# A change to a kernel

A Trainium2 kernel in raw Bass. Each change is traced through the code before it is run; then its result is given, and at the end why.

## The inputs

From the reference program:

~~~python
kernel_name = 'mk_decoder_postln_d1_seqx_r4_8337d4'
~~~

The reference program's inputs, by name, type and shape:

~~~text
x: float32 [16, 256, 256]
ctx_1024: float32 [16, 256, 256]
L0_attn_Wk: float32 [256, 256]
L0_attn_Wq: float32 [256, 256]
L0_attn_Wv: float32 [256, 256]
L0_attn_Wo: float32 [256, 256]
L0_attn_bo: float32 [256]
L0_attn_kln_g: float32 [16]
L0_attn_kln_b: float32 [16]
L0_attn_qln_g: float32 [16]
L0_attn_qln_b: float32 [16]
L0_xattn_Wq: float32 [256, 256]
L0_xattn_bq: float32 [256]
L0_xattn_Wk: float32 [256, 256]
L0_xattn_bk: float32 [256]
L0_xattn_Wv: float32 [256, 256]
L0_xattn_bv: float32 [256]
L0_xattn_Wo: float32 [256, 256]
L0_xattn_bo: float32 [256]
L0_ffn_router_w: float32 [8, 256]
L0_ffn_w1: float32 [8, 512, 256]
L0_ffn_b1: float32 [8, 512]
L0_ffn_w2: float32 [8, 256, 512]
L0_ffn_b2: float32 [8, 256]
~~~

## The kernel

This version passes the check below. Parts that the changes do not touch are left out, as marked.

~~~python
from contextlib import ExitStack
import numpy as np
import concourse.bass as bass
from concourse import mybir
F32 = mybir.dt.float32
BF16 = mybir.dt.bfloat16
I32 = mybir.dt.int32
U32 = mybir.dt.uint32
ALU = mybir.AluOpType
ACT = mybir.ActivationFunctionType
AX = mybir.AxisListType
P = 128
B, T, E, H = 16, 256, 256, 16
D = E // H
NT = T // P
KC = E // P
N = B * T
NE, F, TOPK = 8, 512, 2
FC = F // P
EPS = 1e-5
GRP = 4
NG = H // GRP
NU = NG * NT
SLOTS = ((0, 0), (0, 1), (1, 0), (1, 1), (0, 2), (2, 0))
ROWS = len(SLOTS) * D
MASKED = -1e30
MAGIC = 0x5F3759DF - 2 ** 31
REGION = N + P
PADS = NE * REGION
ROW = 272
COL_CW, COL_ID = E, E + NE
TILES = (TOPK * N + NE * (P - 1)) // P + 1
TILES += TILES % 2
N_CST = 18
N_READY = 12
LNB = 4
class Signal:
    def __init__(self, sem, n, first=0):
        self.sem, self.n, self.first = sem, n, first
    def after(self, b, k=None):
        return (b - self.first) * self.n + (self.n if k is None else k)
    def begun(self, b, k=None):
        v = self.after(b, k)
        return not isinstance(v, int) or v > 0
    def counter(self, b):
        k = [0]
        def count():
            k[0] += 1
            return self.after(b, k[0])
        return count
class Paired:
    def __init__(self, sems, n):
        self.sems, self.n = sems, n
    def after(self, b, p):
        return (b - p) * (self.n // 2) + self.n
# ... lines 56 to 68 left out
def decoder_block(nc, x, xT, ctxT, wqk_self, wv_self, wo_self, wq_x, wk_x, wv_x, wo_x, bo_self, bo_x,
                  gains, shifts, bq_x, bk_x, bv_x, rope, router, w1, b1, w2, b2, consts, tables, out):
    x1_dram = nc.dram_tensor("x1_dram", (N, E), F32, kind="Internal").ap()
    acc_dram = nc.dram_tensor("acc_dram", (N + P, E), F32, kind="Internal").ap()
    xs_dram = nc.dram_tensor("xs_dram", (PADS + P, ROW), F32, kind="Internal").ap()
    part_dram = nc.dram_tensor("part_dram", (2, 3, 2, E, T), BF16, kind="Internal").ap()
    with ExitStack() as ctx:
        def sb(name, shape, dt=F32):
            return ctx.enter_context(nc.sbuf_tensor(name, shape, dt))
        def sem(name):
            return ctx.enter_context(nc.semaphore(name))
        def signal(name, n, first=0):
            return Signal(sem(name), n, first)
        def paired(name, n):
            return Paired([sem(f"{name}_{p}") for p in range(2)], n)
        def apart(eng):
            eng.sem_inc(passed, 1)
# ... lines 86 to 109 left out
        xin = sb("xin", [P, 2, KC, T])
# ... lines 111 to 121 left out
        vaug = mix[:, 0:2048].rearrange("p (a t h d) -> p a t h d", a=2, t=NT, h=H)
# ... lines 123 to 128 left out
        on = mix[:, 3072:3584].rearrange("p (t e) -> p t e", t=NT)
# ... lines 130 to 165 left out
        PS = ctx.enter_context(nc.psum_tensor("PS", [P, 4096], F32))
        S = [PS[:, 0:1024], PS[:, 1024:2048]]
        O = PS[:, 2048:3072]
        M0, M1 = PS[:, 3072:3584], PS[:, 3584:4096]
# ... lines 170 to 173 left out
        xin_in = paired("xin_in", 16)
# ... lines 175 to 177 left out
        v_pe, v_ready = signal("v_pe", 1), signal("v_ready", 1)
# ... lines 179 to 185 left out
        hi_ready, rest_ready = signal("hi_ready", NT), signal("rest_ready", NT)
# ... lines 187 to 190 left out
        maxT_pe, maxT_ready = signal("maxT_pe", 1), signal("maxT_ready", 1)
# ... lines 192 to 194 left out
        pv_pe = signal("pv_pe", NU)
# ... lines 196 to 200 left out
        y_link = signal("y_link", 5 + 2 + 11)
# ... lines 202 to 232 left out
        def groups16(ap):
            return ap[:].rearrange("p t (h d) -> p (t h) d", d=D)
        def bc(ap, n):
            return ap.unsqueeze(len(ap.shape)).to_broadcast(list(ap.shape) + [n])
        def heads4(ap):
            return ap[:].rearrange("p t (q h d) -> p (t q) h d", q=2, d=D)
        def per_head(table):
            a = table.rearrange("p t q d -> p (t q) d").unsqueeze(2)
            return a.to_broadcast([P, NT * 2, H, table.shape[3]])
        def keys_of(cross, t):
            return T if cross else (t + 1) * P
        def queries_of(cross, kt):
            return 0 if cross else kt * P
        TURN_AT = 5
        def routes_last(b, cross):
            return cross and not (isinstance(b, int) and b == B)
        def over(step, in_loop_pairs):
            step(0, False, None, False, 0)
            step(1, False, 0, False, 1)
            step(2, False, 1, False, 0)
            with in_loop_pairs(1, B // 2 - 1) as j:
                step(2 * j + 1, False, 2 * j, False, 1)
                step(2 * j + 2, False, 2 * j + 1, False, 0)
            step(B - 1, False, B - 2, False, 1)
            step(B, True, B - 1, False, 0)
            step(B + 1, True, B, True, 1)
            step(B + 2, True, B + 1, True, 0)
            with in_loop_pairs(B // 2 + 1, B - 1) as j:
                step(2 * j + 1, True, 2 * j, True, 1)
                step(2 * j + 2, True, 2 * j + 1, True, 0)
            step(2 * B - 1, True, 2 * B - 2, True, 1)
            step(None, True, 2 * B - 1, True, 0)
        def over_tiles(step, loop):
            step(0, None, 0)
            step(1, 0, 1)
            step(2, 1, 0)
            with loop(1, TILES // 2 - 1) as i:
                step(2 * i + 1, 2 * i, 1)
                step(2 * i + 2, 2 * i + 1, 0)
            step(TILES - 1, TILES - 2, 1)
            step(None, TILES - 1, 0)
        def over_ln(step, loop):
            step(0, 0)
            step(1, 1)
            with loop(1, N // P // LNB // 2) as i:
                step(2 * i, 0)
                step(2 * i + 1, 1)
        def expert_of(eng, j):
            return eng.value_load(tbli[0:1, 0, bass.ds(j, 1)], min_val=0, max_val=NE - 1)
        block = ctx.enter_context(nc.Block())
        @block.sync
        def _(sp):
            def load(b, cross, p):
                if v_pe.begun(b - 2):
                    sp.wait_ge(v_pe.sem, v_pe.after(b - 2))
                if qk_pe.begun(b - 2):
                    sp.wait_ge(qk_pe.sem, qk_pe.after(b - 2))
                src = (ctxT if cross else xT).rearrange("(c p) n -> p c n", p=P)
                s = b - B if cross else b
                apart(sp)
                sp.dma_start(xin[:, p], src[:, :, bass.ds(s * T, T)]).then_inc(xin_in.sems[p], 16)
                if xb_ready.begun(b - 2):
                    sp.wait_ge(xb_ready.sem, xb_ready.after(b - 2))
                apart(sp)
                if cross:
                    if x1T_pe.begun(b - 2):
                        sp.wait_ge(x1T_pe.sem, x1T_pe.after(b - 2))
                    sp.wait_ge(x1_out.sem, x1_out.after(s))
                nat = (x1_dram if cross else x).rearrange("(n p) e -> p n e", p=P)
                apart(sp)
                sp.dma_start(xnat[:, p], nat[:, bass.ds(s * NT, NT), :]).then_inc(xnat_in.sems[p], 16)
            n = 0
            for dst, src in ((cst, consts), (small, tables), (w_qk, wqk_self), (w_v, wv_self)):
                sp.dma_start(dst[:], src).then_inc(cst_in, 16)
                n += 1
            load(0, False, 0)
            for dst, src in ((gb[:, 0], gains), (gb[:, 1], shifts), (w_o[:], wo_self), (wx_q[:], wq_x),
                             (wx_k[:], wk_x), (wx_v[:], wv_x), (wx_o[:], wo_x), (bo[:, 0], bo_self),
# ... lines 311 to 314 left out
            assert n == N_CST
            def step(f, f_cross, b, b_cross, fp):
                last = isinstance(f, int) and f == 2 * B - 1
                if f is not None and not last:
                    nxt_cross = f_cross or (isinstance(f, int) and f == B - 1)
                    load(f + 1, nxt_cross, 1 - fp)
                if b is not None:
                    sp.wait_ge(maxT_ready.sem, maxT_ready.after(b))
                    sp.dma_start(qst[ROWS:ROWS + 1, 1 - fp], nmaxT[:]).then_inc(max_in.sem, 16)
                if f is not None:
                    sp.wait_ge(lo_ready.sem, lo_ready.after(f))
                    sp.wait_ge(mid_ready.sem, mid_ready.after(f))
# ... lines 327 to 333 left out
                    for s, parts in enumerate(SLOTS):
                        for q, stack in enumerate((qst, kst)):
                            sp.dma_start(stack[s * D:(s + 1) * D, fp],
                                         part_dram[fp, parts[q], q].rearrange("(h d) t -> d h t", d=D)
                                         ).then_inc(stack_in.sem, 16)
                if b is not None:
                    sp.wait_ge(xo_ready.sem, xo_ready.after(b))
                    apart(sp)
                    if b_cross:
                        dst = acc_dram[0:N, :].rearrange("(n p) e -> p n e", p=P)
                        sp.dma_start(dst[:, bass.ds((b - B) * NT, NT), :], pay[:, :, 0:E]
                                     ).then_inc(x2_out.sem, 16)
                    else:
                        dst = x1_dram.rearrange("(n p) e -> p n e", p=P)
                        sp.dma_start(dst[:, bass.ds(b * NT, NT), :], xo[:]).then_inc(x1_out.sem, 16)
# ... lines 349 to 359 left out
            def tile(f, b, fp):
                if f is None:
                    return
                apart(sp)
                first = sp.value_load(tbli[0:1, 1, bass.ds(f, 1)], min_val=0, max_val=PADS)
                if meta_ready.begun(f - 2):
                    sp.wait_ge(meta_ready.sem, meta_ready.after(f - 2))
                apart(sp)
                if xsT_pe.begun(f - 2):
                    sp.wait_ge(xsT_pe.sem, xsT_pe.after(f - 2))
                apart(sp)
                sp.dma_start(rows[:, fp, :], xs_dram[bass.ds(first, P), :]).then_inc(rows_in.sems[fp], 16)
            over_tiles(tile, sp.Fori)
            sp.wait_ge(added.sem, added.after(TILES - 1))
# ... lines 374 to 376 left out
            def load_ln(g, p):
                sp.dma_start(lnx[:, p], acc[bass.ds(g, 1)].rearrange("o p n e -> (o p) n e")
                             ).then_inc(ln_in.sems[p], 16)
            def store_ln(g, p):
                sp.wait_ge(ln_ready.sem, ln_ready.after(g))
                apart(sp)
                sp.dma_start(res[bass.ds(g, 1)].rearrange("o p n e -> (o p) n e"), lnx[:, p]
                             ).then_inc(ln_out.sem, 16)
# ... lines 385 to 395 left out
        @block.tensor
        def _(pe):
            pe.wait_ge(cst_in, 16 * N_CST)
            pe.wait_ge(cst_ready, N_READY)
            def turn_x1(f, fp):
                pe.wait_ge(xnat_in.sems[fp], xnat_in.after(f, fp))
                if onT_ready.begun(f - 2):
                    pe.wait_ge(onT_ready.sem, onT_ready.after(f - 2))
                if x1T_ready.begun(f - 1):
                    pe.wait_ge(x1T_ready.sem, x1T_ready.after(f - 1))
                for t in range(NT):
                    for c in range(KC):
                        o = (c * NT + t) * P
                        ins = pe.transpose(M0[:, o:o + P], xnat[:, fp, t, c * P:(c + 1) * P], ident[:])
                ins.then_inc(x1T_pe.sem, 1)
            def project_v(f, cross, fp):
                pe.wait_ge(xin_in.sems[fp], xin_in.after(f, fp))
                if hi_ready.begun(f - 1):
                    pe.wait_ge(hi_ready.sem, hi_ready.after(f - 1))
                if rest_ready.begun(f - 1):
                    pe.wait_ge(rest_ready.sem, rest_ready.after(f - 1))
                if y_link.begun(f - 2, 1):
                    pe.wait_ge(y_link.sem, y_link.after(f - 2, 1))
                w = wx_v if cross else w_v
                for t in range(NT):
                    for c in range(KC):
                        ins = pe.matmul(M1[:, t * E:(t + 1) * E], xin[:, fp, c, t * P:(t + 1) * P],
                                        w[:, c, :], start=(c == 0), stop=(c == KC - 1))
                ins.then_inc(v_pe.sem, 1)
            def project_qk(f, cross, fp, t):
                if t:
                    pe.wait_ge(qk_ready.sem, qk_ready.after(f, t))
                else:
                    if onT_ready.begun(f - 2):
                        pe.wait_ge(onT_ready.sem, onT_ready.after(f - 2))
                if cross:
                    pe.wait_ge(x1T_ready.sem, x1T_ready.after(f))
                    for w, a, o in ((wx_q, x1T[:], 0), (wx_k, xin[:, fp], E)):
                        for c in range(KC):
                            ins = pe.matmul(M0[:, o:o + E], a[:, c, t * P:(t + 1) * P], w[:, c, :],
                                            start=(c == 0), stop=(c == KC - 1))
                else:
                    for c in range(KC):
                        ins = pe.matmul(M0, xin[:, fp, c, t * P:(t + 1) * P], w_qk[:, c, :],
                                        start=(c == 0), stop=(c == KC - 1))
                ins.then_inc(qk_pe.sem, 1)
            def scores(b, cross, bp, u):
                t, g = divmod(u, NG)
                nk = keys_of(cross, t)
                if u == 0:
                    pe.wait_ge(stack_in.sem, stack_in.after(b))
                if u >= 2:
                    pe.wait_ge(max_ready.sem, max_ready.after(b, u - 1))
                else:
                    if exp_ready.begun(b - 1):
                        pe.wait_ge(exp_ready.sem, exp_ready.after(b - 1))
                for i in range(GRP):
                    h = GRP * g + i
                    o = S[u % 2][:, i * nk:(i + 1) * nk]
                    q = qst[0:ROWS, bp, h, t * P:(t + 1) * P]
                    if cross:
                        ins = pe.matmul(o, q, kst[0:ROWS, bp, h, 0:nk], start=True, stop=True)
                        continue
                    if t:
                        pe.matmul(o[:, 0:t * P], q, kst[0:ROWS, bp, h, 0:t * P], start=True, stop=True)
                    pe.matmul(o[:, t * P:nk], q, kst[0:ROWS, bp, h, t * P:nk], start=True, stop=False)
                    ins = pe.matmul(o[:, t * P:nk], identb[:], maskb[:], start=False, stop=True)
                ins.then_inc(scores_pe.sem, 1)
            def turn_max(b, has_front, f):
                pe.wait_ge(max_ready.sem, max_ready.after(b))
                if has_front:
                    pe.wait_ge(v_ready.sem, v_ready.after(f))
                else:
                    if y_link.begun(b - 1, 1):
                        pe.wait_ge(y_link.sem, y_link.after(b - 1, 1))
                if max_in.begun(b - 1):
                    pe.wait_ge(max_in.sem, max_in.after(b - 1))
                for t in range(NT):
                    ins = pe.transpose(M1[0:H, t * P:(t + 1) * P], nmax[:, t, :], ident[:])
                ins.then_inc(maxT_pe.sem, 1)
            def scores_T(b, cross, bp, u):
                g, kt = divmod(u, NT)
                q0 = queries_of(cross, kt)
                nq = T - q0
                if u == 0:
                    pe.wait_ge(max_in.sem, max_in.after(b))
                if u >= 2:
                    pe.wait_ge(exp_ready.sem, exp_ready.after(b, u - 1))
                for i in range(GRP):
                    h = GRP * g + i
                    ins = pe.matmul(S[u % 2][:, i * nq:(i + 1) * nq],
                                    kst[:, bp, h, kt * P:(kt + 1) * P], qst[:, bp, h, q0:T],
                                    start=True, stop=True)
                ins.then_inc(scoresT_pe.sem, 1)
            def weigh(b, cross, bp, u):
# ... lines 491 to 498 left out
                if cross:
                    pe.wait_ge(exp_ready.sem, exp_ready.after(b, u + 1))
                else:
                    pe.wait_ge(masked.sem, masked.after(b, u + 1))
                parts = ((0, T),) if cross else ((0, P), (P, T)) if kt == 0 else ((P, T),)
                for lo, hi in parts:
                    whole = not cross and hi == P
                    for i in range(GRP):
                        ins = pe.matmul(O[32 * i:32 * i + 32, g * T + lo:g * T + hi],
                                        vaug[:, bp, kt, GRP * g + i, :], pT[:, u % 3, i, lo - q0:hi - q0],
                                        start=(kt == 0), stop=(kt == NT - 1 or whole))
                ins.then_inc(pv_pe.sem, 1)
            def turn_qk(f, cross, b, has_back, t):
                if cross:
                    pe.wait_ge(rope_link.sem, rope_link.after(f))
                else:
                    pe.wait_ge(gain_link.sem, gain_link.after(f))
                M = (M0, M1)[t]
                if has_back and routes_last(b, cross):
                    if t == 0 and x2T_ready.begun(b - 1):
                        pe.wait_ge(x2T_ready.sem, x2T_ready.after(b - 1))
                    if t == 1 and rank_ready.begun(b - 1):
                        pe.wait_ge(rank_ready.sem, rank_ready.after(b - 1))
                if t == 0:
                    pe.wait_ge(qk_ready.sem, qk_ready.after(f))
                elif has_back:
                    pe.wait_ge(maxT_ready.sem, maxT_ready.after(b))
                else:
                    pe.wait_ge(v_ready.sem, v_ready.after(f))
                for j in range(4):
                    ins = pe.transpose(M[:, j * P:(j + 1) * P], qkn[:, t, j * P:(j + 1) * P], ident[:])
                ins.then_inc(turned.sem, 1)
            def turn_o(b, f, has_front):
                for t in range(NT):
                    M = (M0, M1)[t]
                    if has_front:
                        pe.wait_ge(rest_ready.sem, rest_ready.after(f, t + 1))
                        pe.wait_ge(hi_ready.sem, hi_ready.after(f, t + 1))
                    elif t == 0:
                        if x2T_ready.begun(b - 1):
                            pe.wait_ge(x2T_ready.sem, x2T_ready.after(b - 1))
                    else:
                        pe.wait_ge(maxT_ready.sem, maxT_ready.after(b))
                        pe.wait_ge(rank_ready.sem, rank_ready.after(b - 1))
                    if t == 0:
# ... lines 544 to 548 left out
            def project_o(b, cross):
                pe.wait_ge(on_ready.sem, on_ready.after(b))
                for t in range(NT):
                    for c in range(KC):
                        o = (c * NT + t) * P
                        ins = pe.transpose(M0[:, o:o + P], on[:, t, c * P:(c + 1) * P], ident[:])
                ins.then_inc(onT_pe.sem, 1)
                pe.wait_ge(onT_ready.sem, onT_ready.after(b))
                w = wx_o if cross else w_o
                for t in range(NT):
                    for c in range(KC):
                        ins = pe.matmul(M1[:, t * E:(t + 1) * E], onT[:, c, t * P:(t + 1) * P],
                                        w[:, c, :], start=(c == 0), stop=(c == KC - 1))
                ins.then_inc(wo_pe.sem, 1)
            def turn_x2(b, f):
                pe.wait_ge(xo_ready.sem, xo_ready.after(b))
                if logits_pe.begun(b - 1):
                    pe.wait_ge(logits_pe.sem, logits_pe.after(b - 1))
                if f is not None:
                    pe.wait_ge(qk_ready.sem, qk_ready.after(f))
                pe.wait_ge(onT_ready.sem, onT_ready.after(b))
                for t in range(NT):
                    for c in range(KC):
                        o = (c * NT + t) * P
                        ins = pe.transpose(M0[:, o:o + P], pay[:, t, c * P:(c + 1) * P], ident[:])
                ins.then_inc(x2T_pe.sem, 1)
            def rate(b, last_max):
                pe.wait_ge(x2T_ready.sem, x2T_ready.after(b))
                if last_max:
                    pe.wait_ge(maxT_ready.sem, maxT_ready.after(b + 1))
                pe.wait_ge(y_link.sem, y_link.after(b, 1))
                for t in range(NT):
                    for c in range(KC):
                        ins = pe.matmul(M1[:, t * NE:(t + 1) * NE], x2T[:, c, t * P:(t + 1) * P],
                                        rw[:, c, :], start=(c == 0), stop=(c == KC - 1))
                ins.then_inc(logits_pe.sem, 1)
            def count_tokens(b):
                pe.wait_ge(hot_ready.sem, hot_ready.after(b))
                o = 2 * NE
                pe.matmul(M1[:, o:o + NE], trib[:], ohb[:, 0, :], start=True, stop=True)
                pe.matmul(M1[:, o + NE:o + 2 * NE], onesb[:], ohb[:, 0, :], start=True, stop=False)
                pe.matmul(M1[:, o + NE:o + 2 * NE], trib[:], ohb[:, 1, :], start=False, stop=True)
                pe.matmul(M1[:, o + 2 * NE:o + 3 * NE], onesb[:], ohb[:, 0, :], start=True, stop=False)
                pe.matmul(M1[:, o + 2 * NE:o + 3 * NE], onesb[:], ohb[:, 1, :], start=False, stop=True
                          ).then_inc(rank_pe.sem, 1)
            def step(f, f_cross, b, b_cross, fp):
                front, back = f is not None, b is not None
                bp = 1 - fp
                if front:
                    if f_cross:
                        turn_x1(f, fp)
                    project_v(f, f_cross, fp)
                    project_qk(f, f_cross, fp, 0)
                if back:
                    for u in range(NU // 2):
                        scores(b, b_cross, bp, u)
                if front:
                    project_qk(f, f_cross, fp, 1)
                if back:
                    for u in range(NU // 2, NU):
                        scores(b, b_cross, bp, u)
                    turn_max(b, front, f)
                    scores_T(b, b_cross, bp, 0)
                    for u in range(1, NU):
                        scores_T(b, b_cross, bp, u)
                        weigh(b, b_cross, bp, u - 1)
                        if routes_last(b, b_cross):
                            if u == 1:
                                turn_x2(b - 1, f)
                            elif u == 2:
                                rate(b - 1, True)
                            elif u == TURN_AT:
                                count_tokens(b - 1)
                        if front and u == TURN_AT:
                            turn_qk(f, f_cross, b, back, 0)
                            turn_qk(f, f_cross, b, back, 1)
                elif front:
                    turn_qk(f, f_cross, b, back, 0)
                    turn_qk(f, f_cross, b, back, 1)
                if back:
                    weigh(b, b_cross, bp, NU - 1)
                    turn_o(b, f, front)
                    project_o(b, b_cross)
                if not front:
                    turn_x2(b, None)
                    rate(b, False)
                    count_tokens(b)
            over(step, pe.Fori)
            pe.wait_ge(table_ready, 3)
            pe.wait_ge(moe_in, 32)
            def bank(n, p):
                return PS[:, (2 * n + p) * 512:(2 * n + p + 1) * 512]
            def tile(f, b, fp):
                bp = 1 - fp
                if f is not None:
                    pe.wait_ge(rows_in.sems[fp], rows_in.after(f, fp))
                    if xsT_ready.begun(f - 2):
                        pe.wait_ge(xsT_ready.sem, xsT_ready.after(f - 2))
                    for c in range(KC):
                        ins = pe.transpose(bank(0, fp)[:, c * P:(c + 1) * P], rows[:, fp, c * P:(c + 1) * P],
                                           ident[:])
                    ins.then_inc(xsT_pe.sem, 1)
                if b is not None:
                    pe.wait_ge(hact_ready.sem, hact_ready.after(b))
                    if hT_ready.begun(b - 2):
# ... lines 654 to 657 left out
                    ins.then_inc(hT_pe.sem, 1)
                if f is not None:
                    e = expert_of(pe, f)
                    pe.wait_ge(xsT_ready.sem, xsT_ready.after(f))
# ... lines 662 to 667 left out
                    ins.then_inc(h_pe.sem, 1)
                if b is not None:
                    e = expert_of(pe, b)
                    pe.wait_ge(hT_ready.sem, hT_ready.after(b))
# ... lines 672 to 680 left out
        def _(act):
            act.wait_ge(cst_ready, N_READY)
            def copy_x2T(b):
                act.wait_ge(x2T_pe.sem, x2T_pe.after(b))
                act.activation(x2T[:].rearrange("p c t -> p (c t)"), M0, ACT.Copy
                               ).then_inc(x2T_ready.sem, 1)
            def exp_gap(b):
                act.wait_ge(gap_ready.sem, gap_ready.after(b))
                act.activation(pe1[:, 1, :], pe1[:, 0, :], ACT.Exp).then_inc(e_ready.sem, 1)
            def step(f, f_cross, b, b_cross, fp):
                front, back = f is not None, b is not None
                bp = 1 - fp
                if front and f_cross:
                    act.wait_ge(x1T_pe.sem, x1T_pe.after(f))
                    if qk_pe.begun(f - 1):
                        act.wait_ge(qk_pe.sem, qk_pe.after(f - 1))
                    act.activation(x1T[:].rearrange("p c t -> p (c t)"), M0, ACT.Copy
                                   ).then_inc(x1T_ready.sem, 1)
                if front and not f_cross:
                    act.wait_ge(v_pe.sem, v_pe.after(f))
                    if pv_pe.begun(f - 2):
                        act.wait_ge(pv_pe.sem, pv_pe.after(f - 2))
                    act.activation(vaug[:, fp, :, :, 0:D], M1.rearrange("p (t h d) -> p t h d", t=NT, d=D),
                                   ACT.Copy).then_inc(v_ready.sem, 1)
                    if turned.begun(f - 1):
                        act.wait_ge(turned.sem, turned.after(f - 1))
                    for t in range(NT):
                        act.wait_ge(qk_pe.sem, qk_pe.after(f, t + 1))
                        act.activation(qkn[:, t, :], M0, ACT.Copy).then_inc(qk_ready.sem, 1)
                if back:
                    act.wait_ge(maxT_pe.sem, maxT_pe.after(b))
                    act.activation(nmaxT[:], M1[0:H, 0:T], ACT.Copy).then_inc(maxT_ready.sem, 1)
                def weights(u):
                    kt = u % NT
                    nq = T - queries_of(b_cross, kt)
                    act.wait_ge(scoresT_pe.sem, scoresT_pe.after(b, u + 1))
                    if u >= 3:
                        act.wait_ge(pv_pe.sem, pv_pe.after(b, u - 2))
                    else:
                        if pv_pe.begun(b - 1):
                            act.wait_ge(pv_pe.sem, pv_pe.after(b - 1))
                    act.activation(pT[:, u % 3, :, 0:nq],
                                   S[u % 2][:, 0:GRP * nq].rearrange("p (h q) -> p h q", h=GRP),
                                   ACT.Exp).then_inc(exp_ready.sem, 1)
                if back:
                    for u in range(2):
                        weights(u)
                if front and not f_cross:
                    act.wait_ge(centered.sem, centered.after(f))
                    act.activation(sq[:], xc[:], ACT.Square).then_inc(squared.sem, 1)
                if back:
                    if routes_last(b, b_cross):
                        copy_x2T(b - 1)
                    for u in range(2, TURN_AT):
                        weights(u)
                    if routes_last(b, b_cross):
                        exp_gap(b - 1)
                if front:
                    if parts_out.begun(f - 1):
                        act.wait_ge(parts_out.sem, parts_out.after(f - 1))
                    for t in range(NT):
                        act.wait_ge(turned.sem, turned.after(f, t + 1))
                        act.activation(th[:, 0, :, t * P:(t + 1) * P],
                                       (M0, M1)[t].rearrange("p (j q) -> p j q", j=4), ACT.Copy
                                       ).then_inc(hi_ready.sem, 1)
                if back:
                    for u in range(TURN_AT, NU):
                        weights(u)
                if back:
                    act.wait_ge(pv_pe.sem, pv_pe.after(b))
                    if o_pe.begun(b - 1):
                        act.wait_ge(o_pe.sem, o_pe.after(b - 1))
                    act.activation(oT[:, 2:4, :], O[:, 512:1024].rearrange("p (g t) -> p g t", g=2),
                                   ACT.Copy).then_inc(oT_b.sem, 1)
                    act.wait_ge(onT_pe.sem, onT_pe.after(b))
                    if wo_pe.begun(b - 1):
                        act.wait_ge(wo_pe.sem, wo_pe.after(b - 1))
                    act.activation(onT[:].rearrange("p c t -> p (c t)"), M0, ACT.Copy
                                   ).then_inc(onT_ready.sem, 1)
                    if not front:
                        copy_x2T(b)
                        exp_gap(b)
            over(step, act.Fori)
            act.wait_ge(table_ready, 3)
            def tile(f, b, fp):
                if f is None:
                    return
                act.wait_ge(xsT_pe.sem, xsT_pe.after(f))
                if h_pe.begun(f - 2):
                    act.wait_ge(h_pe.sem, h_pe.after(f - 2))
                act.activation(xsT[:, fp], PS[:, fp * 512:fp * 512 + E], ACT.Copy
                               ).then_inc(xsT_ready.sem, 1)
                act.wait_ge(hpre_ready.sem, hpre_ready.after(f))
                if hT_pe.begun(f - 2):
                    act.wait_ge(hT_pe.sem, hT_pe.after(f - 2))
                act.activation(hact[:, fp], hpre[:, fp], ACT.Gelu).then_inc(hact_ready.sem, 1)
            over_tiles(tile, act.Fori)
        @block.vector
        def _(dve):
# ... lines 780 to 795 left out
            dve.wait_ge(cst_ready, N_READY)
            def copy_v(f, fp):
                dve.wait_ge(v_pe.sem, v_pe.after(f))
                if pv_pe.begun(f - 2):
                    dve.wait_ge(pv_pe.sem, pv_pe.after(f - 2))
                src = M1.rearrange("p (t h d) -> p t h d", t=NT, d=D)
                bias = bv[:].rearrange("p (h d) -> p h d", d=D)
                for t in range(NT):
                    ins = dve.tensor_tensor(vaug[:, fp, t, :, 0:D], src[:, t], bias, ALU.add)
                ins.then_inc(v_ready.sem, 1)
            def copy_qk(f, t):
                dve.wait_ge(qk_pe.sem, qk_pe.after(f, t + 1))
                if turned.begun(f - 1):
                    dve.wait_ge(turned.sem, turned.after(f - 1))
                dve.tensor_tensor(qkn[:, t, :], M0, bqk[:].rearrange("p q e -> p (q e)"), ALU.add
                                  ).then_inc(qk_ready.sem, 1)
            def maxima(b, cross, u):
                t, g = divmod(u, NG)
                nk = keys_of(cross, t)
                dve.wait_ge(scores_pe.sem, scores_pe.after(b, u + 1))
                if u == 0:
                    if maxT_pe.begun(b - 1):
                        dve.wait_ge(maxT_pe.sem, maxT_pe.after(b - 1))
                dve.tensor_reduce(nmax[:, t, g * GRP:(g + 1) * GRP],
                                  S[u % 2][:, 0:GRP * nk].rearrange("p (h k) -> p h k", h=GRP),
                                  AX.X, ALU.max, negate=True).then_inc(max_ready.sem, 1)
            def head_norms(f):
                count = norm_link.counter(f)
                dve.wait_ge(qk_ready.sem, qk_ready.after(f))
                gs, hv, v, yy, t0, t1 = (st[:, i, :] for i in range(6))
                dve.tensor_reduce(gs, groups16(qkn), AX.X, ALU.add).then_inc(norm_link.sem, 1)
                dve.wait_ge(norm_link.sem, count())
                if squared.begun(f - 1):
                    dve.wait_ge(squared.sem, squared.after(f - 1))
                dve.scalar_tensor_tensor(out=groups16(xc), in0=bc(gs, D), scalar=-1.0 / D,
                                         in1=groups16(qkn), op0=ALU.mult, op1=ALU.add
                                         ).then_inc(centered.sem, 1)
                dve.wait_ge(squared.sem, squared.after(f))
                dve.tensor_reduce(gs, groups16(sq), AX.X, ALU.add).then_inc(norm_link.sem, 1)
                dve.wait_ge(norm_link.sem, count())
                dve.tensor_scalar(hv, gs, 0.5 / D, 0.5 * EPS, ALU.mult, ALU.add).then_inc(norm_link.sem, 1)
                dve.wait_ge(norm_link.sem, count())
                dve.tensor_scalar(v, gs, 1.0 / D, EPS, ALU.mult, ALU.add).then_inc(norm_link.sem, 1)
                dve.wait_ge(norm_link.sem, count())
                rsqrt_steps(dve, norm_link.sem, count, v, hv, yy, t0, t1)
                dve.tensor_tensor(groups16(qkn), groups16(xc), bc(yy, D), ALU.mult).then_inc(norm_link.sem, 1)
                dve.wait_ge(norm_link.sem, count())
            def rotate(f):
                count = rope_link.counter(f)
                dve.wait_ge(qk_ready.sem, qk_ready.after(f))
                x4, s4 = heads4(qkn), heads4(sq)
                h = D // 2
                dve.tensor_tensor(s4[:, :, :, 0:h], x4[:, :, :, h:D], per_head(cs[:, 1, :, :, 0:h]),
                                  ALU.mult).then_inc(rope_link.sem, 1)
                dve.wait_ge(rope_link.sem, count())
                dve.tensor_tensor(s4[:, :, :, h:D], x4[:, :, :, 0:h], per_head(cs[:, 1, :, :, h:D]),
                                  ALU.mult).then_inc(rope_link.sem, 1)
                dve.wait_ge(rope_link.sem, count())
                dve.wait_ge(cosined.sem, cosined.after(f))
                dve.tensor_tensor(qkn[:], xc[:], sq[:], ALU.add).then_inc(rope_link.sem, 1)
                dve.wait_ge(rope_link.sem, count())
            def finish(b, cross, bp):
                count = y_link.counter(b)
                dve.wait_ge(wo_pe.sem, wo_pe.after(b))
                dve.wait_ge(xb_ready.sem, xb_ready.after(b))
                dve.tensor_tensor(y[:], M1.rearrange("p (t e) -> p t e", t=NT), xb[:, bp], ALU.add
                                  ).then_inc(y_link.sem, 1)
                dve.wait_ge(y_link.sem, count())
                for t in range(NT):
                    dve.bn_stats(bst[:, t, :], y[:, t, :]).then_inc(y_link.sem, 1)
                    dve.wait_ge(y_link.sem, count())
                for t in range(NT):
                    apart(dve)
                    dve.bn_aggr(mv[:, t, :], bst[:, t, :]).then_inc(y_link.sem, 1)
                    dve.wait_ge(y_link.sem, count())
                v, hv, yy, t0, t1 = (ls[:, i, 0:NT] for i in range(5))
                dve.tensor_scalar(v, mv[:, 0:NT, 1], EPS, None, ALU.add).then_inc(y_link.sem, 1)
                dve.wait_ge(y_link.sem, count())
                dve.tensor_scalar(hv, mv[:, 0:NT, 1], 0.5, 0.5 * EPS, ALU.mult, ALU.add).then_inc(y_link.sem, 1)
                dve.wait_ge(y_link.sem, count())
                rsqrt_steps(dve, y_link.sem, count, v, hv, yy, t0, t1)
                if cross:
                    if x2_out.begun(b - 1):
# ... lines 879 to 881 left out
                    if x2T_pe.begun(b - 1):
                        dve.wait_ge(x2T_pe.sem, x2T_pe.after(b - 1))
                else:
                    if x1_out.begun(b - 1):
                        dve.wait_ge(x1_out.sem, x1_out.after(b - 1))
                for t in range(NT):
                    dst = pay[:, t, 0:E] if cross else xo[:, t, :]
                    dve.tensor_scalar(dst, y[:, t, :], mv[:, t, 0:1], ls[:, 2, t:t + 1],
                                      ALU.subtract, ALU.mult).then_inc(xo_ready.sem, 1)
            def choose(b):
                count = router_link.counter(b)
                dve.wait_ge(logits_pe.sem, logits_pe.after(b))
                dve.tensor_copy(lg[:], M1[:, 0:2 * NE].rearrange("p (t e) -> p t e", t=NT)
                                ).then_inc(router_link.sem, 1)
                dve.wait_ge(router_link.sem, count())
# ... lines 897 to 936 left out
                c2 = carry[:].unsqueeze(1).to_broadcast([P, NT, NE])
                dve.tensor_tensor(rank[:], M1[:, 2 * NE:4 * NE].rearrange("p (t e) -> p t e", t=NT),
                                  c2, ALU.add).then_inc(router_link.sem, 1)
                dve.wait_ge(router_link.sem, count())
                dve.tensor_tensor(carry[:], M1[:, 4 * NE:5 * NE], carry[:], ALU.add
                                  ).then_inc(rank_ready.sem, 1)
                for t in range(NT):
                    r2 = rank[:, t, :].unsqueeze(1).to_broadcast([P, TOPK, NE])
                    dve.tensor_tensor(sel[:, t], oh[:, t], r2, ALU.mult).then_inc(router_link.sem, 1)
                    dve.wait_ge(router_link.sem, count())
                dve.tensor_reduce(posf[:], sel[:].rearrange("p t k e -> p (t k) e"), AX.X, ALU.add
                                  ).then_inc(router_link.sem, 1)
                dve.wait_ge(router_link.sem, count())
                dve.tensor_copy(posi[:], posf[:]).then_inc(row_ready.sem, 1)
            def step(f, f_cross, b, b_cross, fp):
                front, back = f is not None, b is not None
                bp = 1 - fp
                if front and f_cross:
                    copy_v(f, fp)
                    copy_qk(f, 0)
                if back:
                    for u in range(NU // 2):
                        maxima(b, b_cross, u)
                if front and f_cross:
                    copy_qk(f, 1)
                if back:
                    for u in range(NU // 2, NU):
                        maxima(b, b_cross, u)
                if front:
                    if f_cross:
                        rotate(f)
                    else:
                        head_norms(f)
                        count = gain_link.counter(f)
                        for a in range(2):
                            dve.tensor_tensor(heads4(qkn), heads4(qkn), per_head(gb[:, a]), (ALU.mult, ALU.add)[a]
                                              ).then_inc(gain_link.sem, 1)
                            dve.wait_ge(gain_link.sem, count())
                if back and routes_last(b, b_cross):
                    choose(b - 1)
                if front:
                    for t in range(NT):
                        dve.wait_ge(turned.sem, turned.after(f, t + 1))
                        dve.wait_ge(hi_ready.sem, hi_ready.after(f, t + 1))
                        if lo_ready.begun(f - 1, t + 1):
                            dve.wait_ge(lo_ready.sem, lo_ready.after(f - 1, t + 1))
                        dve.tensor_tensor(rr[:, t], (M0, M1)[t].rearrange("p (j q) -> p j q", j=4),
                                          th[:, 0, :, t * P:(t + 1) * P], ALU.subtract
                                          ).then_inc(rest_ready.sem, 1)
                        dve.wait_ge(rest_ready.sem, rest_ready.after(f, t + 1))
                        dve.tensor_copy(th[:, 1, :, t * P:(t + 1) * P], rr[:, t]).then_inc(mid_ready.sem, 1)
                        dve.wait_ge(mid_ready.sem, mid_ready.after(f, t + 1))
                        dve.tensor_tensor(th[:, 2, :, t * P:(t + 1) * P], rr[:, t],
                                          th[:, 1, :, t * P:(t + 1) * P], ALU.subtract
                                          ).then_inc(lo_ready.sem, 1)
                if back:
                    dve.wait_ge(pv_pe.sem, pv_pe.after(b))
                    if o_pe.begun(b - 1):
                        dve.wait_ge(o_pe.sem, o_pe.after(b - 1))
                    dve.tensor_copy(oT[:, 0:2, :], O[:, 0:512].rearrange("p (g t) -> p g t", g=2)
                                    ).then_inc(oT_a.sem, 1)
                    for t in range(NT):
                        dve.wait_ge(o_pe.sem, o_pe.after(b, t + 1))
                        m = (M0, M1)[t].rearrange("p (h d) -> p h d", d=32)
                        dve.reciprocal(rec[:, t, :], m[:, :, D]).then_inc(rec_ready.sem, 1)
                        dve.wait_ge(rec_ready.sem, rec_ready.after(b, t + 1))
# ... lines 1003 to 1006 left out
                    finish(b, b_cross, bp)
                    if not front:
                        choose(b)
            over(step, dve.Fori)
# ... lines 1011 to 1043 left out
            def every_j(ap):
                return ap.unsqueeze(1).to_broadcast([P, TILES, NE])
# ... lines 1046 to 1071 left out
            def tile(f, b, fp):
                bp = 1 - fp
                if f is not None:
                    dve.wait_ge(rows_in.sems[fp], rows_in.after(f, fp))
                    dve.tensor_copy(meta[:, fp], rows[:, fp, COL_CW:COL_ID + 1]).then_inc(meta_ready.sem, 1)
                if b is not None:
                    dve.wait_ge(hT_pe.sem, hT_pe.after(b))
                    if y_pe.begun(b - 2):
                        dve.wait_ge(y_pe.sem, y_pe.after(b - 2))
                    dve.tensor_copy(hT[:, bp], PS[:, (4 + bp) * 512:(5 + bp) * 512]
                                    ).then_inc(hT_ready.sem, 1)
                if f is not None:
                    e = expert_of(dve, f)
                    dve.wait_ge(h_pe.sem, h_pe.after(f))
                    if hact_ready.begun(f - 2):
                        dve.wait_ge(hact_ready.sem, hact_ready.after(f - 2))
                    dve.tensor_tensor(hpre[:, fp], PS[:, (2 + fp) * 512:(3 + fp) * 512],
                                      b1s[:, bass.ds(e, 1), :].rearrange("p o f -> p (o f)"), ALU.add
                                      ).then_inc(hpre_ready.sem, 1)
                if b is not None:
                    e = expert_of(dve, b)
                    count = ye_link.counter(b)
# ... lines 1094 to 1106 left out
            def norm(g, p):
                count = ln_link.counter(g)
                dve.wait_ge(ln_in.sems[p], ln_in.after(g, p))
                for n in range(LNB):
                    dve.bn_stats(bst[:, n, :], lnx[:, p, n, :]).then_inc(ln_link.sem, 1)
# ... lines 1112 to 1129 left out
        def _(pool):
# ... lines 1131 to 1134 left out
            def scatter(b):
                pool.wait_ge(row_ready.sem, row_ready.after(b))
                pool.wait_ge(router_link.sem, router_link.after(b))
                apart(pool)
                for t in range(NT):
                    for k in range(TOPK):
                        c = t * TOPK + k
                        pool.indirect_dma_start(
                            out=xs_dram, out_offset=bass.IndirectOffsetOnAxis(ap=posi[:, c:c + 1], axis=0),
                            in_=pay[:, t, :], in_offset=None).then_inc(scattered.sem, 16)
            def step(f, f_cross, b, b_cross, fp):
                front, back = f is not None, b is not None
                if front:
                    pool.wait_ge(xnat_in.sems[fp], xnat_in.after(f, fp))
                    if y_link.begun(f - 2):
                        pool.wait_ge(y_link.sem, y_link.after(f - 2))
                    for t in range(NT):
                        ins = pool.tensor_tensor(xb[:, fp, t, :], xnat[:, fp, t, :],
# ... lines 1153 to 1160 left out
                def mask(u):
                    pool.wait_ge(exp_ready.sem, exp_ready.after(b, u + 1))
                    apart(pool)
                    d = pT[:, u % 3, :, 0:P]
                    pool.affine_select(d, d, [[0, GRP], [1, P]], ALU.is_ge, 0.0, base=0,
                                       channel_multiplier=-1).then_inc(masked.sem, 1)
# ... lines 1167 to 1182 left out
            def tile(f, b, fp):
                if b is None:
                    return
                pool.wait_ge(ye_link.sem, ye_link.after(b))
                if added.begun(b - 1):
                    pool.wait_ge(added.sem, added.after(b - 1))
                apart(pool)
                pool.indirect_dma_start(
                    out=acc_dram, out_offset=bass.IndirectOffsetOnAxis(ap=rowid[:, 1 - fp, 0:1], axis=0),
                    in_=ye[:, 1 - fp], in_offset=None, compute_op=ALU.add).then_inc(added.sem, 16)
# ... lines 1193 to 1212 left out
def kernel(**inputs):
# ... lines 1214 to 1216 left out
    def rows_of(w):
        return w.reshape(-1, P, w.shape[1]).transpose(1, 0, 2)
    def spread(v):
        return np.broadcast_to(v, (P,) + v.shape)
    def qk(q, k):
        return np.broadcast_to(np.stack([q, k]), (P, NT, 2, D))
# ... lines 1223 to 1252 left out
    args = [nc.dram_tensor(k, v.shape, mybir.dt.from_np(v.dtype), kind="ExternalInput").ap()
            for k, v in arrays.items()]
    args.append(nc.dram_tensor("result", (N, E), F32, kind="ExternalOutput").ap())
# ... lines 1256 to 1259 left out
~~~

## The check

Each version is built for the chip and then run in the instruction-level simulator with its race detector on. The run must end, and the outputs must be finite and agree with the reference within bounds. A version can fail by a data race, a semaphore race, a deadlock, NaN or inf, wrong values, a read of memory that it has not written, or a refusal by the build. The simulator fills memory that was never written with NaN and refuses most reads of bytes that still belong to an earlier tile.

## Change 1, to the kernel above

~~~diff
--- before.py
+++ after.py
@@ -408,14 +408,9 @@
                         o = (c * NT + t) * P
                         ins = pe.transpose(M0[:, o:o + P], xnat[:, fp, t, c * P:(c + 1) * P], ident[:])
                 ins.then_inc(x1T_pe.sem, 1)
-            def project_v(f, cross, fp):
-                pe.wait_ge(xin_in.sems[fp], xin_in.after(f, fp))
-                if hi_ready.begun(f - 1):
-                    pe.wait_ge(hi_ready.sem, hi_ready.after(f - 1))
-                if rest_ready.begun(f - 1):
-                    pe.wait_ge(rest_ready.sem, rest_ready.after(f - 1))
-                if y_link.begun(f - 2, 1):
-                    pe.wait_ge(y_link.sem, y_link.after(f - 2, 1))
+            def project_v(f, cross, fp, b):
+                if b is not None:
+                    pe.wait_ge(maxT_ready.sem, maxT_ready.after(b))
                 w = wx_v if cross else w_v
                 for t in range(NT):
                     for c in range(KC):
@@ -426,6 +421,11 @@
                 if t:
                     pe.wait_ge(qk_ready.sem, qk_ready.after(f, t))
                 else:
+                    pe.wait_ge(xin_in.sems[fp], xin_in.after(f, fp))
+                    if hi_ready.begun(f - 1):
+                        pe.wait_ge(hi_ready.sem, hi_ready.after(f - 1))
+                    if rest_ready.begun(f - 1):
+                        pe.wait_ge(rest_ready.sem, rest_ready.after(f - 1))
                     if onT_ready.begun(f - 2):
                         pe.wait_ge(onT_ready.sem, onT_ready.after(f - 2))
                 if cross:
@@ -461,13 +461,10 @@
                     pe.matmul(o[:, t * P:nk], q, kst[0:ROWS, bp, h, t * P:nk], start=True, stop=False)
                     ins = pe.matmul(o[:, t * P:nk], identb[:], maskb[:], start=False, stop=True)
                 ins.then_inc(scores_pe.sem, 1)
-            def turn_max(b, has_front, f):
+            def turn_max(b):
                 pe.wait_ge(max_ready.sem, max_ready.after(b))
-                if has_front:
-                    pe.wait_ge(v_ready.sem, v_ready.after(f))
-                else:
-                    if y_link.begun(b - 1, 1):
-                        pe.wait_ge(y_link.sem, y_link.after(b - 1, 1))
+                if y_link.begun(b - 1, 1):
+                    pe.wait_ge(y_link.sem, y_link.after(b - 1, 1))
                 if max_in.begun(b - 1):
                     pe.wait_ge(max_in.sem, max_in.after(b - 1))
                 for t in range(NT):
@@ -521,8 +518,6 @@
                         pe.wait_ge(rank_ready.sem, rank_ready.after(b - 1))
                 if t == 0:
                     pe.wait_ge(qk_ready.sem, qk_ready.after(f))
-                elif has_back:
-                    pe.wait_ge(maxT_ready.sem, maxT_ready.after(b))
                 else:
                     pe.wait_ge(v_ready.sem, v_ready.after(f))
                 for j in range(4):
@@ -572,8 +567,10 @@
                         o = (c * NT + t) * P
                         ins = pe.transpose(M0[:, o:o + P], pay[:, t, c * P:(c + 1) * P], ident[:])
                 ins.then_inc(x2T_pe.sem, 1)
-            def rate(b, last_max):
+            def rate(b, f, last_max):
                 pe.wait_ge(x2T_ready.sem, x2T_ready.after(b))
+                if f is not None:
+                    pe.wait_ge(v_ready.sem, v_ready.after(f))
                 if last_max:
                     pe.wait_ge(maxT_ready.sem, maxT_ready.after(b + 1))
                 pe.wait_ge(y_link.sem, y_link.after(b, 1))
@@ -597,7 +594,6 @@
                 if front:
                     if f_cross:
                         turn_x1(f, fp)
-                    project_v(f, f_cross, fp)
                     project_qk(f, f_cross, fp, 0)
                 if back:
                     for u in range(NU // 2):
@@ -607,7 +603,10 @@
                 if back:
                     for u in range(NU // 2, NU):
                         scores(b, b_cross, bp, u)
-                    turn_max(b, front, f)
+                    turn_max(b)
+                if front:
+                    project_v(f, f_cross, fp, b)
+                if back:
                     scores_T(b, b_cross, bp, 0)
                     for u in range(1, NU):
                         scores_T(b, b_cross, bp, u)
@@ -616,7 +615,7 @@
                             if u == 1:
                                 turn_x2(b - 1, f)
                             elif u == 2:
-                                rate(b - 1, True)
+                                rate(b - 1, f, True)
                             elif u == TURN_AT:
                                 count_tokens(b - 1)
                         if front and u == TURN_AT:
@@ -631,7 +630,7 @@
                     project_o(b, b_cross)
                 if not front:
                     turn_x2(b, None)
-                    rate(b, False)
+                    rate(b, None, False)
                     count_tokens(b)
             over(step, pe.Fori)
             pe.wait_ge(table_ready, 3)
@@ -697,11 +696,6 @@
                     act.activation(x1T[:].rearrange("p c t -> p (c t)"), M0, ACT.Copy
                                    ).then_inc(x1T_ready.sem, 1)
                 if front and not f_cross:
-                    act.wait_ge(v_pe.sem, v_pe.after(f))
-                    if pv_pe.begun(f - 2):
-                        act.wait_ge(pv_pe.sem, pv_pe.after(f - 2))
-                    act.activation(vaug[:, fp, :, :, 0:D], M1.rearrange("p (t h d) -> p t h d", t=NT, d=D),
-                                   ACT.Copy).then_inc(v_ready.sem, 1)
                     if turned.begun(f - 1):
                         act.wait_ge(turned.sem, turned.after(f - 1))
                     for t in range(NT):
@@ -723,8 +717,15 @@
                                    S[u % 2][:, 0:GRP * nq].rearrange("p (h q) -> p h q", h=GRP),
                                    ACT.Exp).then_inc(exp_ready.sem, 1)
                 if back:
-                    for u in range(2):
-                        weights(u)
+                    weights(0)
+                if front and not f_cross:
+                    act.wait_ge(v_pe.sem, v_pe.after(f))
+                    if pv_pe.begun(f - 2):
+                        act.wait_ge(pv_pe.sem, pv_pe.after(f - 2))
+                    act.activation(vaug[:, fp, :, :, 0:D], M1.rearrange("p (t h d) -> p t h d", t=NT, d=D),
+                                   ACT.Copy).then_inc(v_ready.sem, 1)
+                if back:
+                    weights(1)
                 if front and not f_cross:
                     act.wait_ge(centered.sem, centered.after(f))
                     act.activation(sq[:], xc[:], ACT.Square).then_inc(squared.sem, 1)
@@ -952,7 +953,6 @@
                 front, back = f is not None, b is not None
                 bp = 1 - fp
                 if front and f_cross:
-                    copy_v(f, fp)
                     copy_qk(f, 0)
                 if back:
                     for u in range(NU // 2):
@@ -964,6 +964,7 @@
                         maxima(b, b_cross, u)
                 if front:
                     if f_cross:
+                        copy_v(f, fp)
                         rotate(f)
                     else:
                         head_norms(f)
~~~

### Trace

Step 1, hunks in order.
- `project_v` gains `b`, drops waits on `xin_in`, `hi_ready(f-1)`, `rest_ready(f-1)`, `y_link(f-2,1)`, and gains `maxT_ready.after(b)`. It writes M1 (columns 3584:4096, bank 7) and reads xin.
- `project_qk` at t=0 gains the `xin_in`, `hi_ready`, `rest_ready` waits. It writes M0 (bank 6).
- `turn_max` loses its `v_ready(f)` branch and always waits `y_link(b-1,1)` where begun. It writes M1[0:16].
- `turn_qk` at t=1 now always waits `v_ready(f)`; the `maxT_ready(b)` wait goes.
- `rate` gains `f` and a `v_ready(f)` wait; two call sites follow.
- PE step: `project_v` moves from the start to between `turn_max` and `scores_T(0)`.
- Scalar step: the V copy to vaug moves from the start to between `weights(0)` and `weights(1)`.
- Vector step: `copy_v` moves from the start to after all maxima, before `rotate`.

Step 2, constants. H=16 and GRP=4 give NG=4; NT=2, NU=8. In a step with both halves, b = f-1, so the new M1 order on PE is `turn_max(b)`, `project_v(f)`, then (routed steps) `rate`, `count_tokens`, then `turn_qk` t=1, `turn_o` t=1, `project_o`. Each adjacent pair needs its readers closed.

Step 3, `turn_max` after the previous step's `project_o`. Could PE overwrite M1 while the Vector engine's `finish` still reads it? `finish(f-2)` reads M1 in its first add, which increments `y_link` once. `turn_max(b)` waits `y_link.after(b-1, 1)`, and b-1 = f-2, the value the old `project_v` waited for. At f=1, b=0: (−1)·18+1 = −17, not begun, skipped; no `project_o` has run then. At b=1 the target is 1; at b=2 it is 19. The previous tenant is covered.

Step 4, f=1 alone: step 0 has no back, so the last M1 writer is `turn_qk(0)` t=1, read by Scalar (`hi_ready`) and Vector (`rest_ready`). Does `turn_max(0)` in step 1 precede those reads? `project_qk(1, t=0)` is earlier on PE and waits `hi_ready.after(0)` = 2 and `rest_ready.after(0)`. That wait now covers the later `turn_max` too.

Step 5, `project_v` after `turn_max`. Scalar reads M1[0:16] into nmaxT and increments `maxT_ready`; `project_v` waits `maxT_ready.after(b)`. With b None in step 0 there is no such write and M1 has no earlier tenant. No reader of the maxima remains when V lands, bank conflict included.

Step 6, after `project_v`. The V readers are Scalar (self) or Vector (cross), both ending in `v_ready`. Next M1 writer in a routed step is `rate(b-1, f, True)` at u=2, which waits `v_ready.after(f)` when f is present; `count_tokens` follows it on PE. In unrouted steps the next is `turn_qk` t=1 at u=5, which waits `v_ready.after(f)`. The dropped `maxT_ready(b)` there already held at `project_v`. In routed steps `turn_qk` t=1 also keeps `rank_ready.after(b-1)`. With f None, `project_v` is absent and `rate` keeps its maxT wait.

Step 7, the xin operand. `project_qk(f, ..., 0)` precedes `project_v` on PE and waits `xin_in`, so the removed wait is inherited. Could SP reload the half too soon? `load(f+2)` waits both `v_pe.after(f)` and `qk_pe.after(f)`, so the later V read is protected.

Step 8, does delaying the y_link wait free something else on PE too early? `project_qk(f,0)` writes M0, whose last reader is Scalar's onT copy; it still waits `onT_ready(f-2)`. `turn_x1` has the same wait. `scores` writes banks 0–3 after `exp_ready(b-1)`. Neither touches M1. `turn_x1` also ran ahead of `hi_ready` before; for f ≥ B, `turn_o` in step f-1 already waited `hi_ready(f-1)` and `rest_ready(f-1)`.

Step 9, vaug. The write to vaug[fp] waits `pv_pe(f-2)`; concurrent `weigh(b)` reads vaug[bp], the other half. `weigh(f)` in step f+1 follows PE's `turn_qk(f)` t=1 wait on `v_ready(f)`, also in step 0. Some waits in `weigh` are left out, but this one orders the read.

Step 10, deadlock in a self step (f=3, b=2). Vector does maxima 0–7, freeing `scores` 2–7 and `turn_max`. Scalar has copied qk for t=0,1 and then copies maxima, raising `maxT_ready(2)`. PE runs `project_v(3)`; SP sends the row of maxima; `scores_T(0)` follows. Scalar runs `weights(0)`, then the V copy, whose `v_pe(3)` was issued before `scores_T(0)`. `weights(1)` needs only `scores_T(1)`, which PE issues before `weigh(0)`. The Square wait on `centered(3)` depends on Vector's `head_norms` and complete `qk_ready`, not on V. `turn_qk` at u=5 then finds both `gain_link` and `v_ready`. No cycle.

Step 11, deadlock in a cross step. Vector does `copy_qk(f,0)`, maxima 0–3, `copy_qk(f,1)`, maxima 4–7, then waits `v_pe(f)`. PE reaches `project_v` after `max_ready(b)` and Scalar's `maxT_ready(b)`; in cross Scalar is held before that only by x1T, whose writer is `turn_x1`. `copy_v` then completes before `rotate`, so `rate` at u=2 is fed without waiting on `choose`, which comes later. Last step: f None, no V anywhere. Pool's unseen waits feed `cosined`, and the printed moves do not make that producer wait for V.

Step 12, is `v_ready` raised by two engines without order at B? Scalar's increment for B-1 is waited for by PE in step B-1's `turn_qk` t=1; `project_v(B)` comes later on PE and gates Vector's increment through `v_pe(B)`. The increments are ordered. First-step `project_v(0)`: Scalar raises qk first, V after; PE's `project_qk(0,1)` waits `qk_ready` = 1, supplied before Scalar waits for `v_pe`. No hang.

Step 13, PSUM accumulation. The Trainium skill's PSUM page says a start matmul clears bits over the whole bank and quadrants. `project_v` finishes t=0's pair before t=1 starts, and no other group is open in bank 7 at its new position. The sums hold.

Step 14, forecast. No open fault remains. The riskiest access is `project_v` writing bank 7 directly after the maxima transpose, closed by `pe.wait_ge(maxT_ready.sem, maxT_ready.after(b))`; its later overwrite is closed by the `v_ready` waits in `rate` and `turn_qk`. The version is expected to pass.

Verdict before the run: it passes the check (chance of passing: 90 in 100).

### Result

The version passed the check.

## Why change 1 passed

A near version failed with a data race:

~~~text
RaceCondition: Single-core race (core 0)
READ(xin) without proper synchronization with prior op WRITE(xin) that updates xin_in_1 to 16, but this READ only waited on xin_in_1 >= 0. The prior op is SDMA packets on HWDGE queue of SP (qSPDynamicHW) engines 0,1,2,3,4,5,6,7,8,9,10,11,12,13,14,15 (#20 on engine 0).
Prior Instruction I-76 :  SP DMACopy out=[dt.float32@xin_set+512:[[1024, 128], [256, 2], [1, 256]]] in=[dt.float32@xT_set+256:[[4096, 128], [524288, 2], [1, 256]]] queue=qSPDynamicHW mode=Copy oob_is_err=True cce_op=AluOpType.bypass single_packet=False ant_dge_precooked=True  update:S[xin_in_1]+=16
[cut]
~~~

From that version to this one:

~~~diff
--- before.py
+++ after.py
@@ -410,5 +410,4 @@
                 ins.then_inc(x1T_pe.sem, 1)
             def project_v(f, cross, fp, b):
-                pe.wait_ge(xin_in.sems[fp], xin_in.after(f, fp))
                 if b is not None:
                     pe.wait_ge(maxT_ready.sem, maxT_ready.after(b))
@@ -423,4 +422,5 @@
                     pe.wait_ge(qk_ready.sem, qk_ready.after(f, t))
                 else:
+                    pe.wait_ge(xin_in.sems[fp], xin_in.after(f, fp))
                     if hi_ready.begun(f - 1):
                         pe.wait_ge(hi_ready.sem, hi_ready.after(f - 1))
~~~

The fragile point is the moved first read of `xin`. In the old order `project_v` came before `project_qk` on PE and its `xin_in` wait covered `project_qk` as well. Change 1 moves `project_v` behind both `project_qk` calls, so in a self step `project_qk(f, f_cross, fp, 0)` becomes the first reader of `xin[:, fp]`. Its t=0 branch now holds `pe.wait_ge(xin_in.sems[fp], xin_in.after(f, fp))`, which covers t=1 and the later `project_v` on the same queue.

The near version kept that wait in `project_v`. Its message shows the result: the load into `xin_set+512` from `xT_set+256` raises `xin_in_1` to 16, while the read "only waited on xin_in_1 >= 0". That load is `load(1, False, 1)`. For f=1, p=1 the needed value is (1−1)·8+16 = 16. The reader's instruction is cut; it is likely a matmul of `project_qk(1, False, 1, 0)`.

The deciding rule is that a read which nothing else orders after the DMA's write waits for the DMA's full increment. It comes from the message, and the Trainium skill says the same: only the full 16 means all data has landed.

Bank 7 keeps its order through `y_link(b-1, 1)`, `maxT_ready(b)` and `v_ready(f)`.

On a chip. No chip run of this version is shown, and a pass in the simulator leaves that open.

The trace in hindsight. Step 7 decided it: the `xin_in` wait stands in `project_qk` at t=0, ahead of that call's own read of `xin` and of the moved `project_v`.

Step 8, "whose last reader is Scalar's onT copy", is false in cross steps: `turn_x1` rewrites M0 first, and the x1T copy reads it, closed by `x1T_ready.after(f)`.

Step 10, "`weights(1)` needs only `scores_T(1)`", is false: it also waits for `pv_pe.after(b - 1)`, raised one step earlier.

Step 11, "held before that only by x1T", is false: Scalar also waits for `qk_pe.after(f - 1)`. None of the three opens a cycle.

Steps 9 and 11 touch left-out lines of `weigh` and Pool; the pass settles in the simulator the doubt about `cosined`.

To carry over. When a block that holds a wait is moved behind other readers of the same buffer on its engine, check that the wait now stands before the new first reader, with the DMA's full count.
